# A change to a kernel

A Trainium2 kernel in raw Bass. Each change is traced through the code before it is run; then its result is given, and at the end why.

## The inputs

From the reference program:

~~~python
kernel_name = 'mk_decoder_postln_d1_seqx_r8_c1c582'
~~~

The reference program's inputs, by name, type and shape:

~~~text
x: float32 [16, 128, 128]
ctx_768: float32 [16, 128, 96]
L0_attn_Wq: float32 [128, 128]
L0_attn_Wk: float32 [128, 128]
L0_attn_Wv: float32 [128, 128]
L0_attn_Wo: float32 [128, 128]
L0_xattn_Wv: float32 [64, 128]
L0_xattn_bv: float32 [64]
L0_xattn_Wt: float32 [64, 96]
L0_xattn_bt: float32 [64]
L0_ffn_gate_w: float32 [128, 8]
L0_ffn_w1: float32 [8, 128, 512]
L0_ffn_b1: float32 [8, 512]
L0_ffn_w2: float32 [8, 512, 128]
L0_ffn_b2: float32 [8, 128]
~~~

## The kernel

This version passes the check below. Parts that the changes do not touch are left out, as marked.

~~~python
from contextlib import ExitStack
import concourse.bass as bass
from concourse import mybir
F32 = mybir.dt.float32
F16 = mybir.dt.float16
BF16 = mybir.dt.bfloat16
I32 = mybir.dt.int32
U32 = mybir.dt.uint32
ALU = mybir.AluOpType
ACT = mybir.ActivationFunctionType
AX_X = mybir.AxisListType.X
P = 128
HEADS, HD = 16, 8
EXPERTS, TOP = 8, 2
LN_EPS = 1e-5
NORM_EPS = 1e-6
COS_CAP = 1e8
TINY = 1e-30
W1_SCALE = 16.0
def decoder_layer(nc, x, xT, ctxT, w_qkvT, w_oT, w_xvT, b_v, w_tT, b_t, gate_w, w1, b1T, w2, b2, out):
    T = x.shape[0]
    TILES = T // P
    PAIRS = TILES // 2
    CD, XH = ctxT.shape[0], w_tT.shape[1]
    FF = w1.shape[2]
    FC = FF // P
    ET = 2 * P
    SLOTS = TOP * T // ET + EXPERTS - 1
    RING = 4
    assert RING % 2 == 0 and PAIRS % 2 == 0
    CAP = T + ET
    DUMMIES = EXPERTS - 1
    PADS = (EXPERTS + DUMMIES) * ET // P
    RETURN, WEIGHT = P, P + 1
    ROW = P + 2
    SCAN = HEADS * HD * HD
    x_rows = nc.dram_tensor("x_rows", (EXPERTS * CAP + DUMMIES * ET, ROW), F32, kind="Internal").ap()
    y_rows = nc.dram_tensor("y_rows", (TOP * T + PADS * P, P), F32, kind="Internal").ap()
    with ExitStack() as ctx:
        def sb(name, shape, dt=F32):
            return ctx.enter_context(nc.sbuf_tensor(name, shape, dt))
        def sem(name):
            return ctx.enter_context(nc.semaphore(name))
        wqkv = sb("wqkv", [P, 3 * P])
# ... lines 45 to 60 left out
        before = sb("before", [P, P], BF16)
        ones = sb("ones", [P, P])
        ones16 = sb("ones16", [P, P], BF16)
        half = sb("half", [P, TILES])
        iota_e = sb("iota_e", [P, EXPERTS])
# ... lines 66 to 72 left out
        padding = sb("padding", [P, PADS, ROW])
# ... lines 74 to 125 left out
        rwsum = sb("rwsum", [P, 2])
        chosen = sb("chosen", [P, 2, TOP])
        onehot = sb("onehot", [P, 2 * TOP, EXPERTS])
        member = [sb(f"member{p}", [P, 2, EXPERTS], BF16) for p in range(2)]
        macc = [sb(f"macc{p}", [P, EXPERTS], BF16) for p in range(2)]
        msum = sb("msum", [P, EXPERTS], BF16)
        place = sb("place", [P, 2, EXPERTS])
        placed = sb("placed", [P, 2 * TOP, EXPERTS])
        rowf = sb("rowf", [P, 2 * TOP])
        rowi = [sb(f"rowi{p}", [P, 2 * TOP], I32) for p in range(2)]
        pay = [sb(f"pay{p}", [P, 2, TOP, ROW]) for p in range(2)]
        cnt_i = sb("cnt_i", [P, EXPERTS], I32)
        cup_i = sb("cup_i", [P, EXPERTS], I32)
        nt_i = sb("nt_i", [P, EXPERTS], I32)
        nt = sb("nt", [P, EXPERTS])
        ntc = sb("ntc", [P, EXPERTS])
        past = sb("past", [P, SLOTS, EXPERTS])
        pnt = sb("pnt", [P, SLOTS, EXPERTS])
        ej = sb("ej", [P, SLOTS])
        first_j = sb("first_j", [P, SLOTS])
        off_j = sb("off_j", [P, SLOTS])
        off_rows = sb("off_rows", [P, SLOTS])
        row_j = sb("row_j", [P, SLOTS])
        row_i = sb("row_i", [P, SLOTS], I32)
        e_i = sb("e_i", [P, SLOTS], I32)
        def cut_up(buffer, width):
            flat = buffer[:, :, :].rearrange("p t c -> p (t c)")
            return [flat[:, r * 2 * width:(r + 1) * 2 * width].rearrange("p (t c) -> p t c", t=2) for r in range(RING)]
        xrow = cut_up(kv, ROW)
        y_sb = cut_up(prod, P)
        ridx = [sb(f"ridx{r}", [P, 2], I32) for r in range(RING)]
        wrow = [sb(f"wrow{r}", [P, 2]) for r in range(RING)]
        ysum = sb("ysum", [P, 2, P])
        xeT = [sb(f"xeT{r}", [P, 2 * ET], F16) for r in range(2)]
        g_sb = [sb(f"g_sb{r}", [P, FC * ET]) for r in range(2)]
        y_in = sb("y_in", [P, TOP, TILES, P])
        z1 = w1_raw[:, 0:TILES * P].rearrange("p (t d) -> p t d", d=P)
# ... lines 163 to 169 left out
        ps = ctx.enter_context(nc.psum_tensor("ps", [P, 8, 512], F32))
        bank = [ps[:, b, :] for b in range(8)]
        QKV = ps[:, 0:2, :]
        CUM = [bank[2], bank[3]]
        TR, MM, DOT, GATE = bank[4], bank[5], bank[6], bank[7]
        HB = [[bank[2 * h + f // 2][:, f % 2 * ET:(f % 2 + 1) * ET] for f in range(FC)] for h in range(2)]
        XB = [bank[4], bank[5]]
        YB = [bank[6], bank[7]]
        ld_wqkv, ld_w, ld_ctx, ld_big, ld_w1 = sem("ld_wqkv"), sem("ld_w"), sem("ld_ctx"), sem("ld_big"), sem("ld_w1")
        ld_x = [sem(f"ld_x{p}") for p in range(2)]
        ld_xT = [sem(f"ld_xT{p}") for p in range(2)]
        consts, vconsts = sem("consts"), sem("vconsts")
        tproj, tread, tnorm, tn2_ok, itn_ok, itnT_ps, itnT_ok, itnrow_ps, itnrow_ok = (
            sem(n) for n in ("tproj", "tread", "tnorm", "tn2_ok", "itn_ok", "itnT_ps", "itnT_ok", "itnrow_ps", "itnrow_ok"))
        w1s_ok, w1hi_ok, w1lo_ok = sem("w1s_ok"), sem("w1hi_ok"), sem("w1lo_ok")
        qkv_ps, qkv_read, phi_ok, kv_ok, kcum_ps, kcum_read, qn_ok, cum_ps, prod_ok = (
            sem(n) for n in ("qkv_ps", "qkv_read", "phi_ok", "kv_ok", "kcum_ps", "kcum_read", "qn_ok", "cum_ps", "prod_ok"))
        oT_ps, oT_ok, y_ps, y_read, mv1_ok, ve1_ok, rstd1_ok, nmr1_ok, x1_ok, x1T_ps, x1T_ok, vT_ps, vT_ok = (
            sem(n) for n in ("oT_ps", "oT_ok", "y_ps", "y_read", "mv1_ok", "ve1_ok", "rstd1_ok", "nmr1_ok", "x1_ok", "x1T_ps",
                             "x1T_ok", "vT_ps", "vT_ok"))
        dot_ps, vn2_ok, ivn_ok, dot_read, mv2_ok, ve2_ok, rstd2_ok, nmr2_ok, x2_ok, x2T_ps, x2T_ok = (
            sem(n) for n in ("dot_ps", "vn2_ok", "ivn_ok", "dot_read", "mv2_ok", "ve2_ok", "rstd2_ok", "nmr2_ok", "x2_ok",
                             "x2T_ps", "x2T_ok"))
        gate_ps, gdif_ok, gexp_ok, member_ok, macc_ok, pos_ps, pos_read, row_ok, hi_ok, low_ok = (
            sem(n) for n in ("gate_ps", "gdif_ok", "gexp_ok", "member_ok", "macc_ok", "pos_ps", "pos_read", "row_ok", "hi_ok",
                             "low_ok"))
        apart, w_ok, msum_ok = sem("apart"), sem("w_ok"), sem("msum_ok")
        sent, returns_ok = sem("sent"), sem("returns_ok")
        kept = [sem(f"kept{p}") for p in range(2)]
        scattered = [sem(f"scattered{p}") for p in range(2)]
        norm_in, st1_in, wcos_ok, r2_ok, st2_in, gate_in, row_in = (
            sem(n) for n in ("norm_in", "st1_in", "wcos_ok", "r2_ok", "st2_in", "gate_in", "row_in"))
        cnt_ps, table_ok, tsteps, filled = sem("cnt_ps"), sem("table_ok"), sem("tsteps"), sem("filled")
        ld_row = [sem(f"ld_row{r}") for r in range(RING)]
        xe_ps, xe_ok, ridx_ok, wrow_ok, h_ps, g_ok, y2_ps, y2_ok, yw_ok = (
            sem(n) for n in ("xe_ps", "xe_ok", "ridx_ok", "wrow_ok", "h_ps", "g_ok", "y2_ps", "y2_ok", "yw_ok"))
        returned = [sem(f"returned{r}") for r in range(RING)]
        GROUPS = [(0, 3), (3, 7), (7, 11), (11, 14), (14, TILES)]
        ld_y = [sem(f"ld_y{q}") for q in range(len(GROUPS))]
        POOL_GROUPS = (2, 3)
        kv_pool = sem("kv_pool")
        z1_ok, z1_pool, z_ok = sem("z1_ok"), sem("z1_pool"), sem("z_ok")
        zsteps, mv3_ok, ve3_ok, rstd3_ok, nmr3_ok, o_ok, stored = (
            sem(n) for n in ("zsteps", "mv3_ok", "ve3_ok", "rstd3_ok", "nmr3_ok", "o_ok", "stored"))
        CONSTS = 16
        VCONSTS = 5
        W_LOADS, CTX_LOADS, BIG_LOADS = 4, 3, 3
# ... lines 217 to 219 left out
        y_dram = y_rows[0:TOP * T, :].rearrange("(k t p) d -> p k t d", k=TOP, p=P)
        def pipeline(eng, step):
            for n in range(3):
                step(n, n % 2, n // 2, True, True, n >= 1, n >= 2, False)
            with eng.Fori(1, (PAIRS - 2) // 2) as i:
                step(2 * i + 1, 1, i, True, True, True, True, True)
                step(2 * i + 2, 0, i + 1, True, True, True, True, True)
            for n in range(PAIRS - 1, PAIRS + 3):
                step(n, n % 2, n // 2, n + 1 < PAIRS, n < PAIRS, n <= PAIRS, n <= PAIRS + 1, True)
        def at(n, k):
            return isinstance(n, int) and n == k
        def expert_tiles(eng, step, behind=0):
            for j in range(RING):
                step(j, 0, j)
            with eng.Fori(1, SLOTS // RING) as i:
                for r in range(RING):
                    step(RING * i + r, i, r)
            for j in range(SLOTS // RING * RING, SLOTS + behind):
                step(j, j // RING, j % RING)
        def near(j, i, r, d):
            return j + d, i + (r + d) // RING, (r + d) % RING
        def there(j):
            return not isinstance(j, int) or 0 <= j < SLOTS
        def wait_apart(eng, *pairs):
            for s, value in pairs:
                at_least(eng, s, value)
            eng.sem_inc(apart, 1)
        def at_least(eng, s, value):
            if not isinstance(value, int) or value > 0:
                eng.wait_ge(s, value)
        def pad_experts(eng, experts):
            for e in experts:
                n_e = eng.value_load(cnt_i[0:1, e:e + 1], min_val=0, max_val=T)
                eng.dma_start(x_rows[bass.ds(n_e + e * CAP, ET), :].rearrange("(t p) c -> p t c", p=P),
                              padding[:, e * ET // P:(e + 1) * ET // P, :]).then_inc(filled, 16)
        def row_of(eng, j):
            return eng.value_load(row_i[0:1, bass.ds(j, 1)], min_val=0, max_val=EXPERTS * CAP + (DUMMIES - 1) * ET)
        def outer_operands(p, t, d0, ds):
            k = phi[p][:, t, P:2 * P].rearrange("p (h d o) -> p d h o", d=HD, o=1)[:, d0:d0 + ds, :, :]
            v = v_sb[:, t, :].rearrange("p (o h e) -> p o h e", o=1, e=HD)
            o = kv[:, t, d0 * P:(d0 + ds) * P].rearrange("p (d h e) -> p d h e", d=ds, e=HD)
            return k.broadcast_to([P, ds, HEADS, HD]), v.broadcast_to([P, ds, HEADS, HD]), o
        def load_results(eng, k):
            for r in range(RING):
                eng.wait_ge(returned[r], 2 * 16 * len(range(r, SLOTS, RING)))
            for q, (t0, t1) in enumerate(GROUPS):
                eng.dma_start(y_in[:, k, t0:t1, :], y_dram[:, k, t0:t1, :]).then_inc(ld_y[q], 16)
        block = ctx.enter_context(nc.Block())
        @block.sync
        def _(sp):
            def load_xT(n, p):
                at_least(sp, qkv_ps, n - 1)
                sp.dma_start(xT_sb[p][:, :], xT_dram[:, n, :]).then_inc(ld_xT[p], 16)
            def load_x(n, p):
                at_least(sp, y_read, n - 1)
                sp.dma_start(x_sb[p][:, :, :], x_dram[:, n, :, :]).then_inc(ld_x[p], 16)
            def keep_x2(m, p):
                sp.wait_ge(x2_ok, 2 * (m + 1))
                sp.dma_start(x2_all[:, bass.ds(2 * m, 2), :], x2[p][:, :, :]).then_inc(kept[p], 16)
            sp.sem_inc(kept[0], 16)
            sp.sem_inc(kept[1], 16)
            load_xT(0, 0)
            load_xT(1, 1)
            load_x(0, 0)
            for dst, src in ((wo, w_oT), (wxv, w_xvT), (bv, b_v), (gw, gate_w)):
                sp.dma_start(dst[:, :], src).then_inc(ld_w, 16)
            sp.dma_start(w1_raw[:, :].rearrange("p (e f) -> p e f", e=EXPERTS),
                         w1.rearrange("e d f -> d e f")).then_inc(ld_w1, 16)
            sp.dma_start(w2_sb[:, :].rearrange("p (a d) -> p a d", d=P),
                         w2.rearrange("e (c p) d -> p (e c) d", p=P)).then_inc(ld_big, 16)
            sp.dma_start(b1_sb[:, :], b1T).then_inc(ld_big, 16)
            sp.dma_start(b2_sb[:, :], b2.rearrange("(a e) d -> a (e d)", a=1).broadcast_to([P, EXPERTS * P])).then_inc(ld_big, 16)
            def step(n, p, h, s0, s1, s2, s3, s4):
                if s0 and not at(n, 0):
                    load_xT(n + 1, 1 - p)
                if s1 and not at(n, 0):
                    load_x(n, p)
                if s3:
                    keep_x2(n - 2, p)
            pipeline(sp, step)
            sp.wait_ge(table_ok, 1)
            pad_experts(sp, range(0, EXPERTS, 2))
            sp.wait_ge(table_ok, 3)
            first_rows = [row_of(sp, j) for j in range(RING)]
            sp.wait_ge(filled, 16 * EXPERTS)
            for p in range(2):
                sp.wait_ge(scattered[p], 16 * (p + 2 * TOP * (PAIRS // 2)))
            def load_row(j, i, r):
                at_least(sp, xe_ps, j - RING + 1)
                at_least(sp, wrow_ok, j - RING + 1)
                row = first_rows[j] if isinstance(j, int) and j < RING else row_of(sp, j)
                sp.dma_start(xrow[r], x_rows[bass.ds(row, ET), :].rearrange("(t p) c -> p t c", p=P)).then_inc(ld_row[r], 16)
            expert_tiles(sp, load_row)
            load_results(sp, 0)
            for q, (t0, t1) in enumerate(GROUPS):
                sp.wait_ge(o_ok, t1)
                sp.dma_start(out_dram[:, t0:t1, :], o_sb[:, t0:t1, :]).then_inc(stored, 16)
            sp.wait_ge(stored, 16 * len(GROUPS))
        @block.gpsimd
        def _(pool):
# ... lines 320 to 331 left out
            pool.memset(pick[:, :, :], 1.0).then_inc(consts, 1)
            pool.memset(padding[:, :, :], 0.0).then_inc(consts, 1)
            pool.wait_ge(consts, 10)
            pool.affine_select(out=pick[:, :, :], in_=pick[:, :, :], compare_op=ALU.is_equal, fill=0.0, base=0,
# ... lines 336 to 339 left out
            pool.iota(iota_ei[:, :], [[1, EXPERTS]], base=0, channel_multiplier=0).then_inc(consts, 1)
            pool.iota(base_ei[:, :], [[CAP, EXPERTS]], base=0, channel_multiplier=0).then_inc(consts, 1)
            pool.iota(iota_ji[:, :], [[1, SLOTS]], base=0, channel_multiplier=0).then_inc(consts, 1)
            def inverse_norms():
                pool.wait_ge(tn2_ok, 1)
                pool.tensor_tensor(itn[:, :], tn2[:, :], half[:, :], ALU.pow).then_inc(itn_ok, 1)
            def rstd1_of(m):
                wait_apart(pool, (mv1_ok, 2 * (m + 1)), (nmr1_ok, m), (x1_ok, 2 * m))
                pool.tensor_scalar(ve1[:, :], mv1[:, :, 1], LN_EPS, None, ALU.add).then_inc(ve1_ok, 1)
                pool.wait_ge(ve1_ok, m + 1)
                pool.tensor_tensor(rstd1[:, :], ve1[:, :], half[:, 0:2], ALU.pow).then_inc(rstd1_ok, 1)
            def ivn_of(m):
                pool.wait_ge(vn2_ok, m + 1)
                pool.tensor_tensor(ivn[:, :], vn2[:, :], half[:, 0:2], ALU.pow).then_inc(ivn_ok, 1)
            def outer_rest(n, p):
                pool.wait_ge(qkv_read, 3 * n + 3)
                pool.wait_ge(phi_ok, n + 1)
                at_least(pool, cum_ps, 4 * n)
                k, v, o = outer_operands(p, 1, HD // 2, HD // 2)
                pool.tensor_tensor(o, k, v, ALU.mult).then_inc(kv_pool, 1)
            def rstd2_of(m, p):
                wait_apart(pool, (mv2_ok, 2 * (m + 1)), (nmr2_ok, m), (x2_ok, 2 * m))
                pool.tensor_scalar(ve2[:, :], mv2[p][:, :, 1], LN_EPS, None, ALU.add).then_inc(ve2_ok, 1)
                pool.wait_ge(ve2_ok, m + 1)
                pool.tensor_tensor(rstd2[:, :], ve2[:, :], half[:, 0:2], ALU.pow).then_inc(rstd2_ok, 1)
            def low_half(m, p):
                pool.wait_ge(hi_ok, 2 * (m + 1))
                rows16 = pay[p][:, :, :, 0:P].bitcast(F16)
                both = x2[p][:, :, :].rearrange("p t (o d) -> p t o d", o=1).broadcast_to([P, 2, TOP, P])
                pool.tensor_tensor(rows16[:, :, :, P:2 * P], both, rows16[:, :, :, 0:P], ALU.subtract).then_inc(low_ok, 1)
            def sent_before(m, p, h):
                pool.wait_ge(scattered[1 - p], 16 * (2 * TOP * (h + p) + 1 - p))
                pool.sem_inc(sent, 1)
            def scatter(m, p, tiles=(0, 1)):
                wait_apart(pool, (row_ok, m + 1), (returns_ok, m + 1), (w_ok, m + 1), (low_ok, m + 1))
                for c in range(TOP * tiles[0], TOP * (tiles[-1] + 1)):
                    pool.indirect_dma_start(x_rows, bass.IndirectOffsetOnAxis(ap=rowi[p][:, c:c + 1], axis=0),
                                            pay[p][:, c // TOP, c % TOP, :], None).then_inc(scattered[p], 16)
            def low_w1(e):
                cols = bass.ds(e * FF, FF)
                pool.wait_ge(w1hi_ok, e + 1)
                pool.tensor_tensor(w1_lo[:, cols], w1_raw[:, cols], w1_hi[:, cols], ALU.subtract).then_inc(w1lo_ok, 1)
            pool.wait_ge(consts, CONSTS)
            pool.dma_start(x_rows[EXPERTS * CAP:, :].rearrange("(r p) c -> p r c", p=P),
                           padding[:, EXPERTS * ET // P:, :]).then_inc(scattered[1], 16)
            pool.sem_inc(sent, 1)
            def step(n, p, h, s0, s1, s2, s3, s4):
                if at(n, PAIRS):
                    low_half(n - 3, 1 - p)
                    rstd1_of(n - 1)
# ... lines 390 to 393 left out
                    return
                if at(n, PAIRS + 1):
                    ivn_of(n - 2)
                    scatter(n - 4, p, [1])
# ... lines 398 to 402 left out
                    return
                if at(n, 1):
                    inverse_norms()
                if s4:
# ... lines 407 to 421 left out
            def give_back(j, i, r):
                wait_apart(pool, (yw_ok, 2 * (j + 1)), (ridx_ok, j + 1))
                for t in range(2):
                    pool.indirect_dma_start(y_rows, bass.IndirectOffsetOnAxis(ap=ridx[r][:, t:t + 1], axis=0),
                                            y_sb[r][:, t, :], None).then_inc(returned[r], 16)
            expert_tiles(pool, give_back)
            def add_choices(q):
                t0, t1 = GROUPS[q]
                pool.wait_ge(ld_y[q], 16 * TOP)
                pool.tensor_tensor(z1[:, t0:t1, :], y_in[:, 0, t0:t1, :], y_in[:, 1, t0:t1, :], ALU.add).then_inc(z1_pool, 1)
# ... lines 432 to 439 left out
        def _(pe):
            def ctx_project():
                pe.wait_ge(ld_ctx, 16 * CTX_LOADS)
                for c in range(T // 512):
                    pe.matmul(bank[4 + c][0:XH, :], wt[:, :], ctx_sb[:, c * 512:(c + 1) * 512],
                              start=True, stop=True).then_inc(tproj, 1)
            def ctx_norms():
                pe.wait_ge(tread, 2 * (T // 512))
                for b in range(TILES):
                    last = pe.matmul(GATE[:, b:b + 1], tsq[:, b * P:(b + 1) * P], ones[0:XH, 0:1], start=True, stop=True)
                last.then_inc(tnorm, 1)
            def ctx_turn():
                pe.wait_ge(itn_ok, 1)
                pe.wait_ge(consts, CONSTS)
                pe.transpose(DOT[0:TILES, 0:P], itn[:, :], ident[:, :]).then_inc(itnT_ps, 1)
            def ctx_row(c):
                pe.wait_ge(itnT_ok, 1)
                at_least(pe, itnrow_ok, c - 1)
                for b in range(4):
                    last = pe.matmul([DOT, GATE][c % 2][:, b * P:(b + 1) * P], pick[:, 4 * c + b, :], itnT[:, :],
                                     start=True, stop=True)
                last.then_inc(itnrow_ps, 1)
            def project(n, p, h):
                if at(n, 0):
                    pe.wait_ge(ld_wqkv, 16)
                pe.wait_ge(ld_xT[p], 16 * (h + 1))
                at_least(pe, qkv_read, 3 * n)
                at_least(pe, kcum_read, n)
                for t in range(2):
                    last = pe.matmul(QKV[:, t, 0:3 * P], xT_sb[p][:, t * P:(t + 1) * P], wqkv[:, :], start=True, stop=True)
                last.then_inc(qkv_ps, 1)
            def cum_k(n, p):
                if at(n, 0):
                    pe.wait_ge(consts, 8)
                pe.wait_ge(phi_ok, n + 1)
                pe.wait_ge(qkv_read, 3 * (n + 1))
                for t in range(2):
                    last = pe.matmul(QKV[:, t, 3 * P:4 * P], upto[:, :], phi[p][:, t, P:2 * P], start=True, stop=True)
                last.then_inc(kcum_ps, 1)
            def cum_kv(n, u):
                pe.wait_ge(kv_ok, 2 * n + u // 2 + 1)
                if u == 3:
                    pe.wait_ge(kv_pool, n + 1)
                at_least(pe, prod_ok, 4 * n + u - 1)
                pe.matmul(CUM[u % 2][:, :], upto[:, :], kv[:, u // 2, (u % 2) * 512:(u % 2 + 1) * 512],
                          start=True, stop=True).then_inc(cum_ps, 1)
            def attend(m, t):
                pe.wait_ge(prod_ok, 4 * m + 2 * t + 2)
                at_least(pe, oT_ok, m)
                for d in range(HD):
                    last = pe.matmul(TR[:, t * P:(t + 1) * P], prod[:, t, d * P:(d + 1) * P], ident[:, :],
                                     start=(d == 0), stop=(d == HD - 1))
                last.then_inc(oT_ps, 1)
            def out_proj(m, early=False):
                pe.wait_ge(oT_ok, m + 1)
                if early:
                    pe.wait_ge(x2T_ok, m - 1)
                else:
                    at_least(pe, vT_ok, 2 * m)
                for t in range(2):
                    last = pe.matmul(MM[:, t * P:(t + 1) * P], oT[:, t * P:(t + 1) * P], wo[:, :], start=True, stop=True)
                last.then_inc(y_ps, 1)
            def turn_x1(m, p):
                pe.wait_ge(x1_ok, 2 * (m + 1))
                at_least(pe, dot_read, m)
                for t in range(2):
                    last = pe.transpose(DOT[:, t * P:(t + 1) * P], x1[p][:, t, :], ident[:, :])
                last.then_inc(x1T_ps, 1)
            def cross_v(m, turned, late=False):
                pe.wait_ge(x1T_ok, m + 1)
                pe.wait_ge(y_read, PAIRS if late else m + 1)
                if turned:
                    at_least(pe, x2T_ok, m)
                pe.matmul(MM[0:XH, 0:2 * P], wxv[:, :], x1T[:, :], start=True, stop=True).then_inc(vT_ps, 1)
            def cross_dots(m):
                pe.wait_ge(vT_ok, 2 * (m + 1))
                for t in range(2):
                    pe.matmul(DOT[:, 2 * P + t:2 * P + t + 1], vsq[:, t * P:(t + 1) * P], ones[0:XH, 0:1], start=True, stop=True)
                    last = pe.matmul(DOT[:, t * P:(t + 1) * P], vT[:, t * P:(t + 1) * P],
                                     tT[:, bass.ds(2 * P * m + t * P, P)], start=True, stop=True)
                last.then_inc(dot_ps, 1)
            def turn_x2(m, p):
                pe.wait_ge(x2_ok, 2 * (m + 1))
                pe.wait_ge(vT_ok, 2 * PAIRS if isinstance(m, int) and m >= PAIRS - 2 else 2 * (m + 1))
                pe.wait_ge(y_read, min(m + 2, PAIRS) if isinstance(m, int) else m + 2)
                for t in range(2):
                    last = pe.transpose(MM[:, t * P:(t + 1) * P], x2[p][:, t, :], ident[:, :])
                last.then_inc(x2T_ps, 1)
            def gate(m):
                pe.wait_ge(x2T_ok, m + 1)
                pe.wait_ge(pos_read, m + 1)
                for t in range(2):
                    last = pe.matmul(GATE[:, t * EXPERTS:(t + 1) * EXPERTS], x2T[:, t * P:(t + 1) * P], gw[:, :],
                                     start=True, stop=True)
                last.then_inc(gate_ps, 1)
            def positions(m, p):
                pe.wait_ge(member_ok, m + 1)
                pe.wait_ge(macc_ok, m + 1)
                for t in range(2):
                    o = GATE[:, (2 + t) * EXPERTS:(3 + t) * EXPERTS]
                    pe.matmul(o, before[:, :], member[p][:, t, :], start=True, stop=False)
                    if t == 1:
                        pe.matmul(o, ones16[:, :], member[p][:, 0, :], start=False, stop=False)
                    last = pe.matmul(o, ones16[:, :], macc[p][:, :], start=False, stop=True)
                last.then_inc(pos_ps, 1)
            def step(n, p, h, s0, s1, s2, s3, s4):
                if at(n, PAIRS):
                    attend(n - 1, 0)
                    turn_x2(n - 3, 1 - p)
                    turn_x1(n - 2, p)
                    attend(n - 1, 1)
                    gate(n - 3)
                    out_proj(n - 1, early=True)
                    cross_v(n - 2, True, late=True)
                    cross_dots(n - 2)
                    positions(n - 3, 1 - p)
                    return
                if at(n, PAIRS + 1):
                    turn_x1(n - 2, p)
                    cross_v(n - 2, False, late=True)
                    cross_dots(n - 2)
                    turn_x2(n - 3, 1 - p)
                    gate(n - 3)
                    positions(n - 3, 1 - p)
                    return
                if at(n, 1):
                    pe.wait_ge(ld_w, 16 * W_LOADS)
                if at(n, 2):
                    pe.wait_ge(itnrow_ok, 4)
                if s1:
# ... lines 570 to 580 left out
                if s4:
                    gate(n - 3)
                if at(n, 1):
                    ctx_turn()
                if s1:
# ... lines 586 to 613 left out
            pe.wait_ge(vconsts, VCONSTS)
            pe.wait_ge(macc_ok, PAIRS + 1)
            pe.wait_ge(pos_read, PAIRS + 1)
            pe.matmul(GATE[:, 0:EXPERTS], ones16[:, :], macc[PAIRS % 2][:, :], start=True, stop=True).then_inc(cnt_ps, 1)
            pe.wait_ge(w1hi_ok, EXPERTS)
            pe.wait_ge(w1lo_ok, EXPERTS)
            pe.wait_ge(ld_big, 16 * BIG_LOADS)
            pe.wait_ge(table_ok, 3)
            def turn_rows(j, i, r):
                pe.wait_ge(ld_row[r], 16 * (i + 1))
                at_least(pe, xe_ok, j - 1)
                for c in range(2):
                    for t in range(2):
                        half_row = xrow[r][:, t, 0:P].bitcast(F16)[:, c * P:(c + 1) * P]
                        last = pe.transpose(XB[r % 2][:, (2 * c + t) * P // 2:(2 * c + t + 1) * P // 2].bitcast(F16),
                                            half_row, ident16[:, :])
                last.then_inc(xe_ps, 1)
            def expert_of(j):
                return pe.value_load(e_i[0:1, bass.ds(j, 1)], min_val=0, max_val=EXPERTS - 1)
# ... lines 633 to 652 left out
            def expert_tile(j, i, r):
                if there(j + 1):
                    turn_rows(*near(j, i, r, 1))
                if there(j):
                    experts[r] = expert_of(j)
                    layer1(j, i, r, experts[r])
                if there(j - 1):
                    layer2(*near(j, i, r, -1), experts[r - 1] if r else expert_of(j - 1))
# ... lines 661 to 663 left out
        def _(act):
# ... lines 665 to 669 left out
            def ctx_out():
                act.wait_ge(ld_ctx, 16 * CTX_LOADS)
                for c in range(T // 512):
                    act.wait_ge(tproj, c + 1)
                    cols = slice(c * 512, (c + 1) * 512)
                    act.activation(tT[:, cols], bank[4 + c][0:XH, :], ACT.Identity, bias=bt[:, :]).then_inc(tread, 1)
                    act.activation(tsq[:, cols], bank[4 + c][0:XH, :], ACT.Square, bias=bt[:, :]).then_inc(tread, 1)
            def ctx_turned():
                act.wait_ge(itnT_ps, 1)
                act.activation(itnT[:, :], DOT[0:TILES, 0:P], ACT.Copy).then_inc(itnT_ok, 1)
            def ctx_row_out(c):
                act.wait_ge(itnrow_ps, c + 1)
                act.activation(itn_row[:, c * 512:(c + 1) * 512], [DOT, GATE][c % 2][:, :], ACT.Copy).then_inc(itnrow_ok, 1)
            def qkv_out(n):
                act.wait_ge(qkv_ps, n + 1)
                at_least(act, phi_ok, n)
                act.activation(e_qk[:, :, :], QKV[:, :, 0:2 * P], ACT.Exp).then_inc(qkv_read, 1)
                act.activation(r_qk[:, :, :], QKV[:, :, 0:2 * P], ACT.Relu).then_inc(qkv_read, 1)
                at_least(act, kv_ok, 2 * n)
                at_least(act, kv_pool, n)
                act.activation(v_sb[:, :, :], QKV[:, :, 2 * P:3 * P], ACT.Copy).then_inc(qkv_read, 1)
            def oT_out(m):
                act.wait_ge(oT_ps, 2 * (m + 1))
                at_least(act, y_ps, m)
                act.activation(oT[:, :], TR[:, 0:2 * P], ACT.Copy).then_inc(oT_ok, 1)
            def norm1(m, p):
                act.wait_ge(nmr1_ok, m + 1)
                act.wait_ge(rstd1_ok, m + 1)
                at_least(act, r2_ok, m - 1)
                for t in range(2):
                    act.activation(x1[p][:, t, :], r1[:, t, :], ACT.Identity, bias=nmr1[:, t:t + 1],
                                   scale=rstd1[:, t:t + 1]).then_inc(x1_ok, 1)
            def x1T_out(m):
                act.wait_ge(x1T_ps, m + 1)
                at_least(act, vT_ps, m)
                act.activation(x1T[:, :], DOT[:, 0:2 * P], ACT.Copy).then_inc(x1T_ok, 1)
            def v_out(m):
                act.wait_ge(vT_ps, m + 1)
                at_least(act, dot_ps, m)
                act.activation(vT[:, :], MM[0:XH, 0:2 * P], ACT.Identity, bias=bv[:, :]).then_inc(vT_ok, 1)
                act.activation(vsq[:, :], MM[0:XH, 0:2 * P], ACT.Square, bias=bv[:, :]).then_inc(vT_ok, 1)
            def norm2(m, p, i):
                act.wait_ge(nmr2_ok, m + 1)
                act.wait_ge(rstd2_ok, m + 1)
                act.wait_ge(kept[p], 16 * (i + 1))
                for t in range(2):
                    act.activation(x2[p][:, t, :], r2[p][:, t, :], ACT.Identity, bias=nmr2[:, t:t + 1],
                                   scale=rstd2[:, t:t + 1]).then_inc(x2_ok, 1)
            def x2T_out(m):
                act.wait_ge(x2T_ps, m + 1)
                act.activation(x2T[:, :], MM[:, 0:2 * P], ACT.Copy).then_inc(x2T_ok, 1)
            def high_half(m, p):
                act.wait_ge(x2_ok, 2 * (m + 1))
                act.wait_ge(sent, m + 1)
                for t in range(2):
                    act.activation(pay[p][:, t, :, 0:P // 2].bitcast(F16),
                                   x2[p][:, t, :].rearrange("p (a c) -> p a c", a=1).broadcast_to([P, TOP, P]),
                                   ACT.Copy).then_inc(hi_ok, 1)
            def gate_exp(m):
                act.wait_ge(gdif_ok, m + 1)
                act.activation(gexp[:, :, :], gdif[:, :, :], ACT.Exp).then_inc(gexp_ok, 1)
            def cosine_scale(m):
                act.wait_ge(ivn_ok, m + 1)
                for t in range(2):
                    act.activation(wcos[:, t, :], itn_row[:, bass.ds(2 * P * m + t * P, P)], ACT.Copy,
                                   scale=ivn[:, t:t + 1]).then_inc(wcos_ok, 1)
            def high_w1(e):
                if at(e, 0):
                    act.wait_ge(ld_w1, 16)
                cols = bass.ds(e * FF, FF)
                act.activation(w1_raw[:, cols], w1_raw[:, cols], ACT.Copy, scale=W1_SCALE).then_inc(w1s_ok, 1)
                act.wait_ge(w1s_ok, e + 1)
                act.activation(w1_hi[:, cols], w1_raw[:, cols], ACT.Copy).then_inc(w1hi_ok, 1)
            def step(n, p, h, s0, s1, s2, s3, s4):
# ... lines 744 to 776 left out
                if s3:
                    cosine_scale(n - 2)
                if at(n, 1):
                    ctx_turned()
                    ctx_row_out(0)
                if s2:
                    oT_out(n - 1)
                if at(n, 1):
                    ctx_row_out(1)
                if s0:
                    qkv_out(n + 1)
                if at(n, 1):
                    ctx_row_out(2)
                    ctx_row_out(3)
                if s3:
                    norm2(n - 2, p, h - 1)
                if s2:
                    norm1(n - 1, 1 - p)
            qkv_out(0)
            ctx_out()
            pipeline(act, step)
            act.preload_act_table(ACT.Gelu)
            act.wait_ge(table_ok, 1)
            pad_experts(act, range(1, EXPERTS, 2))
            act.wait_ge(table_ok, 3)
            act.wait_ge(ld_big, 16 * BIG_LOADS)
            def gelu(j, i, r):
                e = act.value_load(e_i[0:1, bass.ds(j, 1)], min_val=0, max_val=EXPERTS - 1)
                act.wait_ge(h_ps, j + 1)
                at_least(act, y2_ps, j - 1)
                for f in range(FC):
                    act.activation(g_sb[r % 2][:, f * ET:(f + 1) * ET], HB[r % 2][f], ACT.Gelu,
                                   bias=b1_sb[:, bass.ds(e * FC + f, 1)], scale=1.0 / W1_SCALE).then_inc(g_ok, 1)
            expert_tiles(act, gelu)
            load_results(act, 1)
            for q, (t0, t1) in enumerate(GROUPS):
# ... lines 813 to 818 left out
        def _(dve):
            def link(s, count, ins):
                ins.then_inc(s, 1)
                dve.wait_ge(s, count)
            dve.memset(ones16[:, :], 1.0).then_inc(vconsts, 1)
            dve.sem_inc(pos_read, 1)
            dve.memset(macc[0][:, :], 0.0).then_inc(macc_ok, 1)
            def more_constants():
                dve.wait_ge(consts, CONSTS)
                dve.tensor_copy(ident16[:, :], ident[:, :]).then_inc(vconsts, 1)
                dve.tensor_copy(iota_e[:, :], iota_ei[:, :]).then_inc(vconsts, 1)
                dve.tensor_copy(base_e[:, :], base_ei[:, :]).then_inc(vconsts, 1)
                dve.tensor_copy(iota_j[:, :], iota_ji[:, :]).then_inc(vconsts, 1)
                dve.wait_ge(vconsts, VCONSTS)
            def ctx_norms_out():
                dve.wait_ge(tnorm, 1)
                dve.tensor_scalar(tn2[:, :], GATE[:, 0:TILES], TINY, None, ALU.max).then_inc(tn2_ok, 1)
            def features(n, p):
                dve.wait_ge(qkv_read, 3 * n + 2)
                dve.scalar_tensor_tensor(out=phi[p][:, :, :], in0=e_qk[:, :, :], scalar=1.0, in1=r_qk[:, :, :],
                                         op0=ALU.min, op1=ALU.add).then_inc(phi_ok, 1)
            def outer(n, p, t, parts=1):
                dve.wait_ge(qkv_read, 3 * n + 3)
                dve.wait_ge(phi_ok, n + 1)
                k, v, o = outer_operands(p, t, 0, HD // parts)
                dve.tensor_tensor(o, k, v, ALU.mult).then_inc(kv_ok, 1)
            def q_dot_sum(n, p):
                dve.wait_ge(kcum_ps, n + 1)
                dve.tensor_tensor(qk[:, :, :], phi[p][:, :, 0:P], QKV[:, :, 3 * P:4 * P], ALU.mult).then_inc(kcum_read, 1)
            def norm_sum(n):
                dve.wait_ge(kcum_read, n + 1)
                dve.tensor_reduce(norm[:, :], qk[:, :, :].rearrange("p t (h d) -> p (t h) d", d=HD), AX_X,
                                  ALU.add).then_inc(norm_in, 1)
            def norm_floor(n):
                dve.wait_ge(norm_in, 3 * n + 1)
                dve.tensor_scalar(normf[:, :], norm[:, :], NORM_EPS, None, ALU.max).then_inc(norm_in, 1)
            def norm_inverse(n):
                dve.wait_ge(norm_in, 3 * n + 2)
                dve.reciprocal(rnorm[:, :], normf[:, :]).then_inc(norm_in, 1)
            def normalize_q(n, p):
                dve.wait_ge(norm_in, 3 * n + 3)
                dve.tensor_tensor(qn[:, :, :].rearrange("p t (h d) -> p (t h) d", d=HD),
                                  phi[p][:, :, 0:P].rearrange("p t (h d) -> p t h d", d=HD),
                                  rnorm[:, :].rearrange("p (t h o) -> p t h o", t=2, o=1).broadcast_to([P, 2, HEADS, HD]),
                                  ALU.mult).then_inc(qn_ok, 1)
# ... lines 864 to 874 left out
            def residual1(m, p, h):
                dve.wait_ge(y_ps, m + 1)
                dve.wait_ge(ld_x[p], 16 * (h + 1))
                at_least(dve, x1_ok, 2 * m)
                dve.tensor_tensor(r1[:, :, :], MM[:, 0:2 * P].rearrange("p (t d) -> p t d", t=2), x_sb[p][:, :, :],
                                  ALU.add).then_inc(y_read, 1)
            def stats1(m, t):
                dve.wait_ge(y_read, m + 1)
                dve.bn_stats(st1[:, t, :], r1[:, t, :]).then_inc(st1_in, 1)
            def moments1(m):
                wait_apart(dve, (st1_in, 2 * (m + 1)), (ve1_ok, m))
                for t in range(2):
                    dve.bn_aggr(mv1[:, t, :], st1[:, t, :]).then_inc(mv1_ok, 1)
            def shift1(m):
                dve.wait_ge(rstd1_ok, m + 1)
                dve.wait_ge(mv1_ok, 2 * (m + 1))
                dve.scalar_tensor_tensor(out=nmr1[:, :], in0=mv1[:, :, 0], scalar=-1.0, in1=rstd1[:, :],
                                         op0=ALU.mult, op1=ALU.mult).then_inc(nmr1_ok, 1)
            def cross_norm(m):
                dve.wait_ge(dot_ps, m + 1)
                dve.tensor_scalar(vn2[:, :], DOT[:, 2 * P:2 * P + 2], TINY, None, ALU.max).then_inc(vn2_ok, 1)
            def cosines(m):
                dve.wait_ge(wcos_ok, 2 * (m + 1))
                dve.scalar_tensor_tensor(out=ucos[:, :, :], in0=wcos[:, :, :], scalar=COS_CAP,
                                         in1=DOT[:, 0:2 * P].rearrange("p (t d) -> p t d", t=2),
                                         op0=ALU.min, op1=ALU.mult).then_inc(dot_read, 1)
            def residual2(m, p):
                dve.wait_ge(dot_read, m + 1)
                dve.wait_ge(x1_ok, 2 * (m + 1))
                at_least(dve, x2_ok, 2 * m)
                dve.tensor_tensor(r2[p][:, :, :], ucos[:, :, :], x1[p][:, :, :], ALU.add).then_inc(r2_ok, 1)
            def stats2(m, p, t):
                dve.wait_ge(r2_ok, m + 1)
                dve.bn_stats(st2[:, t, :], r2[p][:, t, :]).then_inc(st2_in, 1)
            def moments2(m, p):
                wait_apart(dve, (st2_in, 2 * (m + 1)), (ve2_ok, m))
                for t in range(2):
                    dve.bn_aggr(mv2[p][:, t, :], st2[:, t, :]).then_inc(mv2_ok, 1)
            def shift2(m, p):
                dve.wait_ge(rstd2_ok, m + 1)
                dve.wait_ge(mv2_ok, 2 * (m + 1))
                at_least(dve, x2_ok, 2 * m)
                dve.scalar_tensor_tensor(out=nmr2[:, :], in0=mv2[p][:, :, 0], scalar=-1.0, in1=rstd2[:, :],
                                         op0=ALU.mult, op1=ALU.mult).then_inc(nmr2_ok, 1)
            def over_experts(a):
                return a[:, :].rearrange("p (t o) -> p t o", o=1).broadcast_to([P, 2, EXPERTS])
            logits = GATE[:, 0:2 * EXPERTS].rearrange("p (t e) -> p t e", t=2)
            G = 12
            def gate_max(m):
                dve.wait_ge(gate_ps, m + 1)
                dve.tensor_reduce(gmax[:, :], logits, AX_X, ALU.max).then_inc(gate_in, 1)
            def gate_shift(m):
                dve.wait_ge(gate_in, G * m + 1)
                dve.tensor_tensor(gdif[:, :, :], logits, over_experts(gmax), ALU.subtract).then_inc(gdif_ok, 1)
            def gate_sum(m):
                dve.wait_ge(gexp_ok, m + 1)
                dve.tensor_reduce(gsum[:, :], gexp[:, :, :], AX_X, ALU.add).then_inc(gate_in, 1)
            def gate_inverse(m):
                dve.wait_ge(gate_in, G * m + 2)
                dve.reciprocal(rgsum[:, :], gsum[:, :]).then_inc(gate_in, 1)
            def gate_scores(m):
                dve.wait_ge(gate_in, G * m + 3)
                dve.tensor_tensor(score[:, :, :], gexp[:, :, :], over_experts(rgsum), ALU.mult).then_inc(gate_in, 1)
            def gate_top(m):
                wait_apart(dve, (gate_in, G * m + 4))
                for t in range(2):
                    dve.max(top8[:, t, :], score[:, t, :]).then_inc(gate_in, 1)
            def gate_index(m):
                wait_apart(dve, (gate_in, G * m + 6))
                for t in range(2):
                    dve.max_index(idx8[:, t, :], top8[:, t, :], score[:, t, :]).then_inc(gate_in, 1)
            def gate_chosen(m):
                dve.wait_ge(gate_in, G * m + 8)
                dve.tensor_copy(chosen[:, :, :], idx8[:, :, 0:TOP]).then_inc(gate_in, 1)
            def gate_weight_sum(m):
                dve.wait_ge(gate_in, G * m + 6)
                dve.tensor_tensor(wsum[:, :], top8[:, :, 0], top8[:, :, 1], ALU.add).then_inc(gate_in, 1)
            def gate_onehot(m):
                dve.wait_ge(gate_in, G * m + 9)
                dve.tensor_tensor(
                    onehot[:, :, :],
                    iota_e[:, :].rearrange("p (o e) -> p o e", o=1).broadcast_to([P, 2 * TOP, EXPERTS]),
                    chosen[:, :, :].rearrange("p t (k o) -> p (t k) o", o=1).broadcast_to([P, 2 * TOP, EXPERTS]),
                    ALU.is_equal).then_inc(gate_in, 1)
            def gate_weight_inverse(m):
                dve.wait_ge(gate_in, G * m + 10)
                dve.reciprocal(rwsum[:, :], wsum[:, :]).then_inc(gate_in, 1)
            def gate_members(m, p):
                dve.wait_ge(gate_in, G * m + 11)
                hot = onehot[:, :, :].rearrange("p (t k) e -> p t k e", k=TOP)
                dve.tensor_tensor(member[p][:, :, :], hot[:, :, 0, :], hot[:, :, 1, :], ALU.add).then_inc(member_ok, 1)
            def gate_weights(m, p):
                dve.wait_ge(gate_in, G * m + 12)
                dve.tensor_tensor(pay[p][:, :, :, WEIGHT], top8[:, :, 0:TOP],
                                  rwsum[:, :].rearrange("p (t o) -> p t o", o=1).broadcast_to([P, 2, TOP]),
                                  ALU.mult).then_inc(w_ok, 1)
            def members_sum(m, p):
                dve.wait_ge(member_ok, m + 1)
                dve.tensor_tensor(msum[:, :], member[p][:, 0, :], member[p][:, 1, :], ALU.add).then_inc(msum_ok, 1)
            def members_count(m, p):
                dve.wait_ge(msum_ok, m + 1)
                dve.tensor_tensor(macc[1 - p][:, :], macc[p][:, :], msum[:, :], ALU.add).then_inc(macc_ok, 1)
            def return_rows(m, p):
                dve.wait_ge(sent, m + 1)
                dve.tensor_copy(pay[p][:, :, :, RETURN].bitcast(I32), returns[:, bass.ds(2 * m, 2), :]).then_inc(returns_ok, 1)
            def row_base(m):
                dve.wait_ge(pos_ps, m + 1)
                dve.tensor_tensor(place[:, :, :], GATE[:, 2 * EXPERTS:4 * EXPERTS].rearrange("p (t e) -> p t e", t=2),
                                  base_e[:, :].rearrange("p (o e) -> p o e", o=1).broadcast_to([P, 2, EXPERTS]),
                                  ALU.add).then_inc(pos_read, 1)
            def row_pick(m):
                dve.wait_ge(pos_read, m + 2)
                dve.tensor_tensor(
                    placed[:, :, :].rearrange("p (t k) e -> p t k e", k=TOP),
                    onehot[:, :, :].rearrange("p (t k) e -> p t k e", k=TOP),
                    place[:, :, :].rearrange("p t (o e) -> p t o e", o=1).broadcast_to([P, 2, TOP, EXPERTS]),
                    ALU.mult).then_inc(row_in, 1)
            def row_sum(m):
                dve.wait_ge(row_in, 2 * m + 1)
                dve.tensor_reduce(rowf[:, :], placed[:, :, :], AX_X, ALU.add).then_inc(row_in, 1)
            def row_index(m, p):
                dve.wait_ge(row_in, 2 * m + 2)
                dve.tensor_copy(rowi[p][:, :], rowf[:, :]).then_inc(row_ok, 1)
            def step(n, p, h, s0, s1, s2, s3, s4):
                m2, m3, m4 = n - 1, n - 2, n - 3
                if at(n, PAIRS):
# ... lines 1001 to 1019 left out
                    members_sum(m4, 1 - p)
                    members_count(m4, 1 - p)
                    cross_norm(m3)
                    row_base(m4)
                    row_pick(m4)
                    row_sum(m4)
                    row_index(m4, 1 - p)
                    cosines(m3)
                    residual2(m3, p)
                    stats2(m3, p, 0)
                    stats2(m3, p, 1)
                    moments2(m3, p)
                    shift2(m3, p)
                    return
                if at(n, PAIRS + 1):
                    cross_norm(m3)
                    return_rows(m4, 1 - p)
                    cosines(m3)
                    residual2(m3, p)
                    gate_max(m4)
                    stats2(m3, p, 0)
                    gate_shift(m4)
                    stats2(m3, p, 1)
                    gate_sum(m4)
                    moments2(m3, p)
# ... lines 1045 to 1142 left out
            dve.wait_ge(cnt_ps, 1)
            dve.tensor_copy(cnt_i[:, :], GATE[:, 0:EXPERTS]).then_inc(table_ok, 1)
            dve.wait_ge(table_ok, 1)
            link(tsteps, 1, dve.tensor_scalar(cup_i[:, :], cnt_i[:, :], float(ET - 1), None, ALU.add))
            link(tsteps, 2, dve.tensor_scalar(nt_i[:, :], cup_i[:, :], ET.bit_length() - 1, None, ALU.logical_shift_right))
# ... lines 1148 to 1159 left out
            link(tsteps, 11, dve.scalar_tensor_tensor(out=row_j[:, :], in0=ej[:, :], scalar=float(CAP), in1=off_rows[:, :],
                                              op0=ALU.mult, op1=ALU.add))
            dve.tensor_copy(row_i[:, :], row_j[:, :]).then_inc(table_ok, 1)
            dve.tensor_scalar(e_i[:, :], ej[:, :], float(EXPERTS - 1), None, ALU.min).then_inc(table_ok, 1)
            dve.wait_ge(table_ok, 3)
            dve.wait_ge(ld_big, 16 * BIG_LOADS)
            def take(j, i, r):
                dve.wait_ge(xe_ps, j + 1)
                at_least(dve, h_ps, j - 1)
                dve.tensor_copy(xeT[r % 2][:, :], XB[r % 2][:, 0:ET].bitcast(F16)).then_inc(xe_ok, 1)
            def take_returns(j, i, r):
                dve.wait_ge(ld_row[r], 16 * (i + 1))
                at_least(dve, returned[r], 2 * 16 * i)
                dve.tensor_copy(ridx[r][:, :], xrow[r][:, :, RETURN].bitcast(I32)).then_inc(ridx_ok, 1)
                dve.tensor_copy(wrow[r][:, :], xrow[r][:, :, WEIGHT]).then_inc(wrow_ok, 1)
            def give(j, i, r):
# ... lines 1176 to 1185 left out
            def expert_tile(j, i, r):
                if there(j + 1):
                    take(*near(j, i, r, 1))
                if there(j - 1):
                    give(*near(j, i, r, -1))
                if there(j):
                    take_returns(j, i, r)
            take(0, 0, 0)
            expert_tiles(dve, expert_tile, behind=1)
            for p in range(2):
                dve.wait_ge(kept[p], 16 * (PAIRS // 2 + 1))
            def shift3(q):
                t0, t1 = GROUPS[q]
                dve.wait_ge(rstd3_ok, q + 1)
                dve.scalar_tensor_tensor(out=nmr3[:, t0:t1], in0=mv3[:, t0:t1, 0], scalar=-1.0, in1=rstd3[:, t0:t1],
                                         op0=ALU.mult, op1=ALU.mult).then_inc(nmr3_ok, 1)
# ... lines 1202 to 1220 left out
def kernel(x, ctx_768, L0_attn_Wq, L0_attn_Wk, L0_attn_Wv, L0_attn_Wo, L0_xattn_Wv, L0_xattn_bv, L0_xattn_Wt, L0_xattn_bt,
# ... lines 1222 to 1225 left out
    def flat(a):
        a = np.asarray(a)
        return a.reshape(-1, a.shape[-1])
    def columns(a):
        return np.ascontiguousarray(np.asarray(a).T)
    batch, seq, hidden = np.shape(x)
    experts, ff = np.shape(L0_ffn_b1)
# ... lines 1233 to 1249 left out
    ins = {n: nc.dram_tensor(f"{n}_dram", a.shape, mybir.dt.from_np(a.dtype), kind="ExternalInput").ap()
           for n, a in arrays.items()}
    out = nc.dram_tensor("out_dram", (batch * seq, hidden), mybir.dt.float32, kind="ExternalOutput").ap()
# ... lines 1253 to 1256 left out
~~~

## The check

Each version is built for the chip and then run in the instruction-level simulator with its race detector on. The run must end, and the outputs must be finite and agree with the reference within bounds. A version can fail by a data race, a semaphore race, a deadlock, NaN or inf, wrong values, a read of memory that it has not written, or a refusal by the build. The simulator fills memory that was never written with NaN and refuses most reads of bytes that still belong to an earlier tile. The race detector takes semaphore waits and drains, with what follows from them, as order. Queue order serves between TensorE's matmuls and transposes, except in the row-tile case below; on another engine it does not order a compute instruction's write after an earlier compute instruction's read, whatever the distance. It also counts as data races, when nothing orders them, two engines on one PSUM bank and 32-partition quadrant, reads included; two matmuls from different row tiles of one tiling mode into one bank and quadrant; and two Pool instructions in which different Q7 cores both read or both write the same 16 partitions, the cores being counted from each operand's start partition. A wait on an engine's compute instruction covers its earlier compute instructions. Most reads of SBUF or PSUM bytes last written under another tensor's name are refused, padding included.

## Change 1, to the kernel above

~~~diff
--- before.py
+++ after.py
@@ -29,6 +29,8 @@
     RING = 4
     assert RING % 2 == 0 and PAIRS % 2 == 0
     CAP = T + ET
+    LEFT = 2
+    FILL = (2 * LEFT * P + ET) // ET
     DUMMIES = EXPERTS - 1
     PADS = (EXPERTS + DUMMIES) * ET // P
     RETURN, WEIGHT = P, P + 1
@@ -135,6 +137,7 @@
         rowi = [sb(f"rowi{p}", [P, 2 * TOP], I32) for p in range(2)]
         pay = [sb(f"pay{p}", [P, 2, TOP, ROW]) for p in range(2)]
         cnt_i = sb("cnt_i", [P, EXPERTS], I32)
+        early_i = sb("early_i", [P, EXPERTS], I32)
         cup_i = sb("cup_i", [P, EXPERTS], I32)
         nt_i = sb("nt_i", [P, EXPERTS], I32)
         nt = sb("nt", [P, EXPERTS])
@@ -199,6 +202,7 @@
         scattered = [sem(f"scattered{p}") for p in range(2)]
         norm_in, st1_in, wcos_ok, r2_ok, st2_in, gate_in, row_in = (
             sem(n) for n in ("norm_in", "st1_in", "wcos_ok", "r2_ok", "st2_in", "gate_in", "row_in"))
+        early_ps, early_ok = sem("early_ps"), sem("early_ok")
         cnt_ps, table_ok, tsteps, filled = sem("cnt_ps"), sem("table_ok"), sem("tsteps"), sem("filled")
         ld_row = [sem(f"ld_row{r}") for r in range(RING)]
         xe_ps, xe_ok, ridx_ok, wrow_ok, h_ps, g_ok, y2_ps, y2_ok, yw_ok = (
@@ -247,11 +251,12 @@
         def at_least(eng, s, value):
             if not isinstance(value, int) or value > 0:
                 eng.wait_ge(s, value)
-        def pad_experts(eng, experts):
-            for e in experts:
-                n_e = eng.value_load(cnt_i[0:1, e:e + 1], min_val=0, max_val=T)
-                eng.dma_start(x_rows[bass.ds(n_e + e * CAP, ET), :].rearrange("(t p) c -> p t c", p=P),
-                              padding[:, e * ET // P:(e + 1) * ET // P, :]).then_inc(filled, 16)
+        def pad_experts(eng):
+            for e in range(EXPERTS):
+                n_e = eng.value_load(early_i[0:1, e:e + 1], min_val=0, max_val=T - 2 * LEFT * P)
+                for k in range(FILL):
+                    eng.dma_start(x_rows[bass.ds(n_e + e * CAP + k * ET, ET), :].rearrange("(t p) c -> p t c", p=P),
+                                  padding[:, e * ET // P:(e + 1) * ET // P, :]).then_inc(filled, 16)
         def row_of(eng, j):
             return eng.value_load(row_i[0:1, bass.ds(j, 1)], min_val=0, max_val=EXPERTS * CAP + (DUMMIES - 1) * ET)
         def outer_operands(p, t, d0, ds):
@@ -294,14 +299,14 @@
                     load_xT(n + 1, 1 - p)
                 if s1 and not at(n, 0):
                     load_x(n, p)
+                if at(n, PAIRS + 3 - LEFT):
+                    sp.wait_ge(early_ok, 1)
+                    pad_experts(sp)
                 if s3:
                     keep_x2(n - 2, p)
             pipeline(sp, step)
-            sp.wait_ge(table_ok, 1)
-            pad_experts(sp, range(0, EXPERTS, 2))
             sp.wait_ge(table_ok, 3)
             first_rows = [row_of(sp, j) for j in range(RING)]
-            sp.wait_ge(filled, 16 * EXPERTS)
             for p in range(2):
                 sp.wait_ge(scattered[p], 16 * (p + 2 * TOP * (PAIRS // 2)))
             def load_row(j, i, r):
@@ -371,6 +376,8 @@
                 pool.wait_ge(scattered[1 - p], 16 * (2 * TOP * (h + p) + 1 - p))
                 pool.sem_inc(sent, 1)
             def scatter(m, p, tiles=(0, 1)):
+                if at(m, PAIRS - LEFT):
+                    pool.wait_ge(filled, 16 * EXPERTS * FILL)
                 wait_apart(pool, (row_ok, m + 1), (returns_ok, m + 1), (w_ok, m + 1), (low_ok, m + 1))
                 for c in range(TOP * tiles[0], TOP * (tiles[-1] + 1)):
                     pool.indirect_dma_start(x_rows, bass.IndirectOffsetOnAxis(ap=rowi[p][:, c:c + 1], axis=0),
@@ -528,6 +535,8 @@
             def gate(m):
                 pe.wait_ge(x2T_ok, m + 1)
                 pe.wait_ge(pos_read, m + 1)
+                if at(m, PAIRS - LEFT):
+                    pe.wait_ge(early_ok, 1)
                 for t in range(2):
                     last = pe.matmul(GATE[:, t * EXPERTS:(t + 1) * EXPERTS], x2T[:, t * P:(t + 1) * P], gw[:, :],
                                      start=True, stop=True)
@@ -553,6 +562,10 @@
                     cross_v(n - 2, True, late=True)
                     cross_dots(n - 2)
                     positions(n - 3, 1 - p)
+                    pe.wait_ge(macc_ok, PAIRS - LEFT + 1)
+                    pe.wait_ge(pos_read, PAIRS - LEFT + 1)
+                    pe.matmul(GATE[:, 4 * EXPERTS:5 * EXPERTS], ones16[:, :], macc[(PAIRS - LEFT) % 2][:, :],
+                              start=True, stop=True).then_inc(early_ps, 1)
                     return
                 if at(n, PAIRS + 1):
                     turn_x1(n - 2, p)
@@ -796,8 +809,6 @@
             ctx_out()
             pipeline(act, step)
             act.preload_act_table(ACT.Gelu)
-            act.wait_ge(table_ok, 1)
-            pad_experts(act, range(1, EXPERTS, 2))
             act.wait_ge(table_ok, 3)
             act.wait_ge(ld_big, 16 * BIG_LOADS)
             def gelu(j, i, r):
@@ -1029,6 +1040,8 @@
                     stats2(m3, p, 0)
                     stats2(m3, p, 1)
                     moments2(m3, p)
+                    dve.wait_ge(early_ps, 1)
+                    dve.tensor_copy(early_i[:, :], GATE[:, 4 * EXPERTS:5 * EXPERTS]).then_inc(early_ok, 1)
                     shift2(m3, p)
                     return
                 if at(n, PAIRS + 1):
~~~

### Trace

1. The diff in order:
   - `LEFT = 2`, `FILL = (2*2*128 + 256)//256 = 3`.
   - New SBUF `early_i` [P, 8] I32; new semaphores `early_ps`, `early_ok`.
   - `pad_experts` reads `early_i` and issues 3 DMAs per expert into `x_rows`, each adding 16 to `filled`.
   - SP calls it at n = PAIRS+1 and loses its waits on `table_ok` 1 and `filled`.
   - Pool's `scatter` at m = PAIRS-2 waits `filled` for 384.
   - PE's `gate` at m = PAIRS-2 waits `early_ok`. PE's step PAIRS gains a matmul into `GATE[:, 32:40]`.
   - ACT loses its pads.
   - DVE's step PAIRS gains a wait and a copy to `early_i`.

2. Sizes. `T // 512` context chunks match `ctx_row(0..3)`, so T = 2048, TILES = 16, PAIRS = 8, CAP = 2304. `early_i` costs 32 bytes per partition, and the printed semaphores total about 120, under the 256 on the core, of which some are reserved. The DMA rows run to n_e + e·2304 + 2·256 + 256. With n_e at most 2048-512 = 1536 this is e·2304 + 2304, the end of the expert's own region. A token picks an expert at most once, so 6 pairs give at most 1536 and `max_val` holds.

3. Is `macc` the right count? `macc_ok` gets 1 from the memset and 1 per `members_count`. After pairs 0..5 it is 7, and PE waits for `PAIRS - LEFT + 1` = 7. Pair 5 has p = 1 and writes `macc[1 - 1]` = `macc[0]`; PE reads `macc[6 % 2]` = `macc[0]`. Pair 5 is `m4 = n - 3` at n = 8, in DVE's step PAIRS. `ones16` times `macc` (both BF16, small integers, fp32 sum) gives the total on each partition. The next writer of `macc[0]` is pair 7's count, which DVE issues after its own `wait_ge(early_ps, 1)`, so the write follows PE's read.

4. Can the matmul collide in bank 7? Before it PE waits for `pos_read` 7: 1 from `sem_inc` and 6 from `row_base(0..5)`. That covers DVE's earlier bank reads, logits of pair 5 included, since members come from them. `start=True` clears the bank's written bits, and the Trainium skill's PSUM page warns that this breaks any other open group in that bank and quadrant. `positions(5)` closed both of its groups earlier on PE, and no later matmul accumulates on them. The bits do no harm.

5. Can PE write bank 7 while DVE copies columns 32:40? After the early matmul, PE's step 9 runs `turn_x1`, `cross_v`, `cross_dots` and `turn_x2`, which write DOT and MM. Its first GATE write is `gate(6)`, with n - 3 = 6 a Python integer, so the new `pe.wait_ge(early_ok, 1)` is emitted. The copy has finished by then. A DVE read of PSUM into 32-bit SBUF is legal, and float counts convert exactly.

6. Is there a cycle between PE and DVE? PE at the end of step 8 needs `row_base(5)`. Its printed inputs are `pos_ps` from `positions(5)`, just before on PE, and `cross_norm(6)` before it needs `cross_dots(6)`, also earlier in step 8. DVE then reaches `early_ps` after `moments2(6)`, which needs `ve2_ok` 6, that is pairs 0..5. `gate(6)` needs `early_ok`, but `turn_x2(6)` ahead of it already needs `x2_ok` 14, hence `shift2(6)`, hence a point on DVE after the copy. The new wait adds no cycle here. Lines 1001 to 1019 of DVE's step are left out.

7. Does SP block somebody? At n = 8 SP runs `keep_x2(6)`, which needs normalised pair 6. At n = 9 it waits `early_ok`, pads, then runs `keep_x2(7)`. Pool holds `scatter(6)` until `filled` is 384. Pair 6's `x2` needs Pool's `rstd2_of(6)`; `scatter(6)` itself needs `low_half(6)`, which waits `hi_ok`, which waits that same `x2`. So `rstd2_of(6)` must already sit ahead of `scatter(6)` on Pool. `norm2(7)` waits for `kept[1]` of pair 5, not for `keep_x2(7)`. No loop closes.

8. Is the `scatter` wait emitted, and enough? n - 3 or n - 4 equals 6 only at n = 9 or 10, both unrolled, so m is an integer there. The printed call with `[1]` at n = 9 is `scatter(5)`, without the wait. All 8·3 DMAs add 16, total 384 = `16 * EXPERTS * FILL`; the full sum means every pad has landed. `scatter(7)` is later on Pool's queue and is issued after that wait. Pool's step is partly left out, but every scatter of pair 6 made through this function carries the wait, even if split by tile.

9. May pads overlap scatters of pairs 0..5 still in flight? Those rows lie below `base + early count`, while pads start at that count. They name different bytes, so no order is needed. Scatters of pairs 6 and 7 land within 512 rows of the start and overwrite pads only after step 8's wait.

10. Does padding still cover each expert's last tile? The final count is at most early + 512. Its tile end is less than 256 rows further, below early + 768. Each block maps row 128t + p to `padding[p, 2e + t]`, so copies repeat with period 256. Any run of under 256 remaining pads therefore holds distinct entries, and whatever return rows `padding` carries stay distinct within the tile.

11. Is `padding` complete before SP reads it? SP formerly learned this through `table_ok`. Now `early_ok` follows the PE matmul, and PE's `ctx_turn` waited `consts` for CONSTS = 16 at step 1. Pool's memset and later constants are included, and Pool itself sends `padding` out after that same wait.

12. SP's `load_row` lost `filled`. It still waits both `scattered` totals: `scattered[0]` = 16·4·4 includes pair 6, and `scattered[1]` = 16·(1 + 16) includes pair 7. Both pairs' scatters were issued after Pool's `filled` wait, so the order pads → scatters → loads carries over. The loop's `row_of` follows `table_ok` 3.

13. ACT now goes from the Gelu preload to `table_ok` 3; that wait covers `e_i`. `cnt_i` remains for the slot table. Nobody rewrites `early_i`, so SP's eight loads after `early_ok` see one value. `early_ps` and `early_ok` have one increment each, and `filled` is awaited only at its total, so no wait can be met by alternatives.

14. Weighing: no fault is found in the printed lines. The riskiest new access is the pads writing 768 rows, into which pairs 6 and 7 later scatter. `pool.wait_ge(filled, 16 * EXPERTS * FILL)` closes it. Second is the copy from GATE, closed by `pe.wait_ge(early_ok, 1)` in `gate`. What remains is the left-out step lines. The forecast is a pass.

Verdict before the run: it passes the check (chance of passing: 88 in 100).

### Result

The version passed the check. It also gave the right result on a Trainium2 chip.

## Why change 1 passed

A near version failed with a data race:

~~~text
PsumBankConflict: PSUM bank conflict (core 0): PE WRITE(ps) and the earlier DVE READ(ps) both use PSUM bank 7, partitions 0-31, and nothing orders them: the earlier instruction is DVE instruction #329 and engine PE is only synchronized with DVE instructions through #327.
Prior Instruction I-4269 : DVE TensorTensor wait:S[pos_ps]>=6 out=[dt.float32@place_set:[[16, 128], [1, 16]]] in=[dt.float32@ps_set+3600:[[4096, 128], [1, 16]], dt.float32@base_e_set:[[8, 128], [0, 2], [1, 8]]] op=AluOpType.add  update:S[pos_read]++1
[cut]
~~~

From that version to this one:

~~~diff
--- before.py
+++ after.py
@@ -536,4 +536,6 @@
                 pe.wait_ge(x2T_ok, m + 1)
                 pe.wait_ge(pos_read, m + 1)
+                if at(m, PAIRS - LEFT):
+                    pe.wait_ge(early_ok, 1)
                 for t in range(2):
                     last = pe.matmul(GATE[:, t * EXPERTS:(t + 1) * EXPERTS], x2T[:, t * P:(t + 1) * P], gw[:, :],
@@ -562,4 +564,5 @@
                     positions(n - 3, 1 - p)
                     pe.wait_ge(macc_ok, PAIRS - LEFT + 1)
+                    pe.wait_ge(pos_read, PAIRS - LEFT + 1)
                     pe.matmul(GATE[:, 4 * EXPERTS:5 * EXPERTS], ones16[:, :], macc[(PAIRS - LEFT) % 2][:, :],
                               start=True, stop=True).then_inc(early_ps, 1)
~~~

The weak point is the added matmul into `GATE[:, 4 * EXPERTS:5 * EXPERTS]`. It writes bank 7 while DVE's `row_base(5)` may still read columns 16 to 31 of that bank. The columns differ, but the Trainium skill's PSUM page says that two engines in one bank and quadrant collide even at disjoint columns, and the check counts that as a race.

`pe.wait_ge(macc_ok, PAIRS - LEFT + 1)` covers DVE only up to `members_count(5)`. DVE's order is `members_count`, `cross_norm`, `row_base`, so the read comes two instructions later.

The near version's message matches. Its DVE read waits `S[pos_ps]>=6`, so m = 5. It starts at `ps_set+3600`, which is 7·512 + 16, and increments `pos_read`. PE is synchronized through #327 and the read is #329, the same distance of two. The PE instruction is not named; the early matmul is the likely one.

`pe.wait_ge(pos_read, PAIRS - LEFT + 1)` asks for 7: one `sem_inc` and `row_base` of pairs 0 to 5. The last is the read named.

The other hunk orders `gate(6)` behind the `early_i` copy. The printed chain `shift2(6)`, `norm2(6)`, `turn_x2(6)` already seems to do so; the hunk alone was not run.

The trace in hindsight. The forecast was right, and step 4 decided it: it counted `pos_read` as "1 from `sem_inc` and 6 from `row_base(0..5)`", which makes 7 and is the wait that the near version lacked. 

Step 6 leaned on DVE lines left out of step PAIRS, steps 7 and 8 on a partly unprinted Pool step, and step 11 on unprinted constant lines. The passing run settles for this kernel the doubts on deadlock, on the order of pads and scatters, and on the contents of `padding`.

To carry over. When a matmul is added into spare columns of a PSUM bank that another engine reads, check that its wait covers that engine's last earlier read of the bank and quadrant. A wait on the matmul's operand may stop an instruction or two short.
